# A change to a kernel

A Trainium2 kernel in raw Bass. Each change is traced through the code before it is run; then its result is given, and at the end why.

## The inputs

The reference program's inputs, by name, type and shape:

~~~text
x: float32 [3125, 256]
src: int32 [50000]
dst: int32 [50000]
edge_type_200: int32 [50000]
edge_type_8: int32 [50000]
L0_gnn_W1: float32 [256, 256]
L0_gnn_b1: float32 [256]
L0_gnn_W2: float32 [256, 256]
L0_gnn_b2: float32 [256]
L0_gnn_W3: float32 [256, 256]
L0_gnn_b3: float32 [256]
L1_gnn_weight: float32 [8, 256, 256]
L1_gnn_gamma: float32 [256]
L1_gnn_beta: float32 [256]
L2_gnn_W0_self: float32 [256, 256]
L2_gnn_W0_neigh: float32 [256, 256]
L2_gnn_b0: float32 [256]
L2_gnn_W1_self: float32 [256, 256]
L2_gnn_W1_neigh: float32 [256, 256]
L2_gnn_b1: float32 [256]
L2_gnn_W2_self: float32 [256, 256]
L2_gnn_W2_neigh: float32 [256, 256]
L2_gnn_b2: float32 [256]
L3_gnn_rel_emb: float32 [200, 256]
L3_gnn_weight_neighbor: float32 [256, 256]
L3_gnn_a: float32 [768, 1]
L3_gnn_W3: float32 [768, 768]
L3_gnn_loop_weight: float32 [256, 256]
L3_gnn_evolve_loop_weight: float32 [256, 256]
~~~

## The kernel

This version passes the check below. Parts that the changes do not touch are left out, as marked.

~~~python
import concourse.bass as bass
from concourse import mybir
from contextlib import ExitStack
F32 = mybir.dt.float32
BF16 = mybir.dt.bfloat16
F16 = mybir.dt.float16
I16 = mybir.dt.int16
I32 = mybir.dt.int32
ALU = mybir.AluOpType
ACT = mybir.ActivationFunctionType
AX = mybir.AxisListType
P = 128
N = 3125
D = 256
E = 50000
NT = -(-N // P)
# ... lines 17 to 29 left out
UN = 5
# ... lines 31 to 33 left out
        self.sem = ctx.enter_context(nc.semaphore(name))
# ... lines 35 to 38 left out
    def inc(self, ins, times=1):
# ... lines 40 to 48 left out
def edge_memory(nc, ctx, c, part):
# ... lines 50 to 62 left out
    c.xs = sb("xs", [P, UN, D])
# ... lines 64 to 66 left out
    c.bias = sb("bias", [P, 3, D])
# ... lines 68 to 79 left out
def allocate(nc, ctx, c):
    def sb(name, shape, dt=F32):
        return ctx.enter_context(nc.sbuf_tensor(name, shape, dt))
    def sem(name):
        return Count(ctx, nc, name)
# ... lines 85 to 92 left out
    c.ident = sb("ident", [P, P])
    c.ones = sb("ones", [P, P])
# ... lines 95 to 98 left out
    c.psum = [ctx.enter_context(nc.psum_tensor(f"bank{k}", [P, 512], F32)) for k in range(8)]
# ... lines 100 to 103 left out
    c.s_store = sem("stored")
# ... lines 105 to 109 left out
    c.s_scaled = sem("tile_scaled")
    c.s_tr = sem("tile_transposed")
    c.s_xt = sem("tile_xt_ready")
    c.s_lin = sem("tile_product_done")
    c.s_out = sem("tile_out_ready")
    c.s_odd = sem("odd_banks_out")
    c.s_slot = [sem(f"slot_stored{k}") for k in range(UN)]
    c.s_cols = sem("columns_staged")
    c.s_by = sem("scores_read_off")
    c.s_alpha = sem("alpha_ready")
    c.s_score = sem("scores_ready")
    c.s_rel = sem("relation_steps")
# ... lines 122 to 127 stand in the diff
    c.s_post = sem("tile_sum_ready")
    c.s_row = [sem(f"tile_loaded{k}") for k in range(2)]
    c.s_sent = [sem(f"tile_sent{k}") for k in range(2)]
    c.s_split = sem("groups_split")
    c.s_keep = sem("counts_kept")
    c.s_back = [sem(f"counts_loaded{k}") for k in range(NT // UN)]
    c.s_round = sem("counts_rounded")
# ... lines 135 to 138 left out
    c.planes = nc.dram_tensor("visit_planes", [6, P, NIP], F32, kind="Internal").ap()
    c.counts = nc.dram_tensor("count_matrix", [NT // UN, P, NT, UN * P], F16, kind="Internal").ap()
    c.rests = nc.dram_tensor("count_rests", [NT, P, NT * P], F16, kind="Internal").ap()
    c.xbuf = nc.dram_tensor("layer_input", [NT * P, D], F32, kind="Internal").ap()
    c.hbuf = [nc.dram_tensor(f"hidden{k}", [NT * P, D], F32, kind="Internal").ap() for k in range(2)]
    c.rec = nc.dram_tensor("edge_records", [EP, 4], I32, kind="Internal").ap()
    c.rtab = nc.dram_tensor("relation_table", [NT * P * NREL, D], F32, kind="Internal").ap()
    c.ltab = nc.dram_tensor("scored_table", [NT * P, D + 4], F32, kind="Internal").ap()
    c.tab = nc.dram_tensor("row_table", [NT * P, D], F32, kind="Internal").ap()
def phase_constants_and_planes(nc, c, p):
# ... lines 149 to 151 left out
    with nc.Block() as block:
        @block.gpsimd
        def _(pool):
# ... lines 155 to 163 left out
            ch.inc(nc.gpsimd.memset(c.ones[:, :], 1.0))
# ... lines 165 to 178 left out
        def _(dve):
# ... lines 180 to 182 left out
            ch.inc(v.tensor_scalar(c.ident[:, :], c.lane[:, :], p.part_no[:, 0:1], None, ALU.is_equal))
# ... lines 184 to 191 left out
            ch.step(v.tensor_tensor_scan(p.run[:, :, :].rearrange("p t j -> p (t j)"),
                                         p.zero[:, 0:1].broadcast_to([P, (NT + 1) * NC]), flat, 0.0,
                                         ALU.add, ALU.add))
# ... lines 195 to 198 left out
        def _(pe):
            pe.wait_ge(c.s_dve.sem, c.s_dve.n)
            nc.tensor.matmul(c.psum[0][:, 0:NT + 1], p.lower[:, :], p.cnt[:, :], start=True, stop=True)
            nc.tensor.matmul(c.psum[1][:, 0:NT + 1], c.ones[:, :], p.cnt[:, :], start=True, stop=True
                             ).then_inc(c.s_pe.sem, 1)
# ... lines 204 to 206 left out
    with nc.Block() as block:
        pe1 = c.s_pe.n
        @block.vector
        def _(dve):
# ... lines 211 to 214 left out
            ch.step(v.tensor_tensor_scan(p.base[:, 1:nb + 1], p.zero[:, 0:1].broadcast_to([P, nb]),
                                         c.psum[1][:, 0:nb], 0.0, ALU.add, ALU.add))
            ch.step(v.tensor_tensor(p.corr[:, :], p.base[:, 0:nb], c.psum[0][:, 0:nb], ALU.add))
            ch.step(v.tensor_tensor(p.corr[:, :], p.corr[:, :], p.before[:, 0:nb], ALU.subtract))
            ch.step(v.tensor_scalar(p.corr[:, :], p.corr[:, :], -1.0, None, ALU.add))
            ch.step(v.tensor_tensor(p.run[:, :, :], p.run[:, :, :],
                                    p.corr[:, :].unsqueeze(2).broadcast_to([P, nb, NC]), ALU.add))
            ch.step(v.tensor_tensor(p.run[:, :, :], p.run[:, :, :], p.inb[:, :, :], ALU.mult))
            ch.step(v.tensor_reduce(p.place[:, :], p.run[:, :, :].rearrange("p t j -> p j t"), AX.X, ALU.add))
# ... lines 224 to 227 left out
            ch.step(v.tensor_reduce(p.moved[:, 0:1], p.off[:, :], AX.X, ALU.add))
        @block.tensor
        def _(pe):
            pe.wait_ge(c.s_dve.sem, c.s_dve.n)
            nc.tensor.matmul(c.psum[2][:, 0:1], c.ones[:, :], p.moved[:, 0:1], start=True, stop=True
                             ).then_inc(c.s_pe.sem, 1)
    c.s_pe.n += 1
    with nc.Block() as block:
        dve1, pool1 = c.s_dve.n, c.s_pool.n
        @block.vector
        def _(dve):
            ch = Chain(dve, c.s_dve)
            ch.step(nc.vector.tensor_scalar(p.flag[:, 0:1], c.psum[2][:, 0:1], 1.0, None, ALU.min))
        @block.gpsimd
        def _(pool):
# ... lines 243 to 250 left out
            with pool.Else():
                with pool.Fori(0, NC) as j:
# ... lines 253 to 256 left out
                    nc.gpsimd.tensor_tensor(p.spare[:, 0:1], p.place_i[:, 0:1], p.place_i[:, 0:1], ALU.add)
# ... lines 258 to 260 left out
def phase_visits(nc, c, p):
# ... lines 262 to 266 left out
    with nc.Block() as block:
        @block.scalar
        def _(act):
            act.dma_start(tiles_view(c.xbuf), c.x[:, :, :]).then_inc(c.s_input.sem, 16)
        @block.gpsimd
        def _(pool):
            ch = Chain(pool, c.s_pool)
            ch.inc(nc.gpsimd.memset(p.last_dst[:, :], 0))
            ch.inc(nc.gpsimd.iota(p.visit_no[:, :], [[1, NIP]], base=0, channel_multiplier=0,
                                  allow_small_or_imprecise_dtypes=True))
            ch.inc(nc.gpsimd.iota(p.chunk_no[:, :], [[P, NQ]], base=0, channel_multiplier=1,
                                  allow_small_or_imprecise_dtypes=True))
        @block.sync
        def _(sp):
            sp.wait_ge(c.s_pool.sem, pool0 + 1)
            ends = c.rec.rearrange("(j e) k -> j (e k)", e=P)
            with nc.allow_non_contiguous_dma(reason="one word per chunk"):
                for q in range(NQ):
                    rows = P if q < NQ - 1 else tail
                    sp.dma_start(p.last_dst[0:rows, q:q + 1], ends[q * P:q * P + rows, 4 * (P - 1) + 1:4 * (P - 1) + 2]
                                 ).then_inc(c.s_load.sem, 16)
        @block.vector
        def _(dve):
# ... lines 290 to 301 left out
            with dve.Fori(1, NC // NLO // 2) as it:
                for s in range(2):
                    dve.wait_ge(c.s_pe.sem, pe0 + it * 2 + s)
                    onehots(it * 2 + 1 + s, (1 + s) % 2).then_inc(c.s_sel.sem, 1)
        @block.tensor
        def _(pe):
# ... lines 308 to 316 left out
            with pe.Fori(0, NC // NLO // 2) as it:
                for s in range(2):
                    pe.wait_ge(c.s_sel.sem, it * 2 + 2 + s)
# ... lines 320 to 344 left out
        def _(pe):
            pe.wait_ge(c.s_dve.sem, c.s_dve.n)
            for q in range(NQ):
                nc.tensor.matmul(c.psum[0][:, :], c.ones[:, :], p.gone[:, q, :],
                                 start=q == 0, stop=q == NQ - 1)
            ins = nc.tensor.matmul(c.psum[6][:, 0:1], c.ones[:, :], p.many[:, 0:1], start=True, stop=True)
            ins.then_inc(c.s_pe.sem, 1)
# ... lines 352 to 354 left out
        def _(dve):
            ch = Chain(dve, c.s_dve)
            v = nc.vector
            ch.inc(v.tensor_scalar(c.heavy[0:1, 0:1], c.psum[6][0:1, 0:1], 1.0, None, ALU.min))
            ch.step(v.tensor_scalar(p.chunk_row[:, :], c.psum[0][:, :], float(NC - 1), None, ALU.min))
            ch.step(v.tensor_tensor(p.tile_f[:, :], p.visit_no[:, :], p.chunk_row[:, :], ALU.subtract))
        @block.tensor
        def _(pe):
            pe.wait_ge(c.s_dve.sem, c.s_dve.n)
            for q in range(NQ):
                ins = nc.tensor.transpose(c.psum[1][:, q * P:(q + 1) * P], p.chunk_row[:, q * P:(q + 1) * P],
                                          c.ident[:, :])
            ins.then_inc(c.s_pe.sem, 1)
# ... lines 368 to 371 left out
        def _(dve):
            ch = Chain(dve, c.s_dve)
            ch.step(nc.vector.tensor_copy(p.chunk_of[:, :], c.psum[1][:, 0:NQ * P:P]))
            dve.wait_ge(c.s_fetch.sem, 16 * NQ)
            for k in range(4):
                ch.inc(nc.vector.tensor_copy(p.fetched_f[:, :, k, :],
                                             p.fetched[:, :, :].rearrange("p q (e k) -> p q e k", k=4)[:, :, :, k]))
        @block.gpsimd
        def _(pool):
            pool.wait_ge(c.s_dve.sem, dve1 + 1)
            rows = c.rec.rearrange("(j e) k -> j (e k)", e=P)
            for q in range(NQ):
                nc.gpsimd.indirect_dma_start(p.fetched[:, q, :], None, rows,
                                             bass.IndirectOffsetOnAxis(p.chunk_of[:, q:q + 1], 0)
                                             ).then_inc(c.s_fetch.sem, 16)
        @block.tensor
        def _(pe):
            pe.wait_ge(c.s_dve.sem, c.s_dve.n)
            for k in range(4):
                for q in range(NQ):
                    ins = nc.tensor.transpose(c.psum[2 + k][:, q * P:(q + 1) * P], p.fetched_f[:, q, k, :],
                                              c.ident[:, :])
            ins.then_inc(c.s_pe.sem, 1)
    c.s_pe.n += 1
    with nc.Block() as block:
# ... lines 397 to 427 left out
        def _(sp):
            sp.wait_ge(c.s_dve.sem, c.s_dve.n)
            for k, plane in enumerate((c.col_dst, p.src_plain, c.col_et)):
                sp.dma_start(c.planes[k, :, :], plane[:, :]).then_inc(c.s_store.sem, 16)
            for k, plane in enumerate((c.col_src, c.col_src8)):
                sp.dma_start(c.planes[3 + k, :, :].bitcast(I32), plane[:, :]).then_inc(c.s_store.sem, 16)
            sp.wait_ge(c.s_store.sem, c.s_store.n + 16 * 5)
            sp.wait_ge(c.s_input.sem, 16)
    c.s_store.n += 16 * 5
def phase_rsqrt(nc, c, out, inp, n):
    dve0, act0 = c.s_dve.n, c.s_scaled.n
    root, sq = c.root[:, 0:n], c.root[:, n:2 * n]
    with nc.Block() as block:
        @block.scalar
        def _(act):
            nc.scalar.activation(root, inp[:, :], ACT.Sqrt).then_inc(c.s_scaled.sem, 1)
        @block.vector
        def _(dve):
            ch = Chain(dve, c.s_dve)
            v = nc.vector
            dve.wait_ge(c.s_scaled.sem, act0 + 1)
# ... lines 449 to 474 left out
        p.before = sb("p_before", [P, NT + 2])
# ... lines 476 to 521 left out
def gather_groups(nc, c, pool, table, index, width):
    st0, mm0 = c.s_stage.n, c.s_mm.n
    def group(g, slot, first):
# ... lines 525 to 528 left out
        pool.wait_ge(c.s_stage.sem, g + (st0 + 1))
        nc.gpsimd.tensor_tensor(c.idle[:, 0:1], c.node_no[:, 0:1], c.node_no[:, 0:1], ALU.add)
# ... lines 531 to 536 left out
    with pool.Fori(1, NG // DEEP) as it:
        for slot in range(DEEP):
            group(it * DEEP + slot, slot, False)
def phase_edges(nc, c, m, table, index):
# ... lines 541 to 543 left out
    with nc.Block() as block:
        @block.gpsimd
        def _(pool):
            gather_groups(nc, c, pool, table, index, D)
        @block.vector
        def _(dve):
            def group(g, half, first):
                if not first:
# ... lines 552 to 556 left out
                if not (first and half == 0):
# ... lines 558 to 566 left out
            with dve.Fori(1, NG // 2) as it:
                for half in range(2):
                    group(it * 2 + half, half, False)
        @block.tensor
        def _(pe):
# ... lines 572 to 574 left out
            def group(g, slot, turn, first):
# ... lines 576 to 578 left out
                for j in range(GRP):
                    k = slot * GRP + j
                    pe.wait_ge(c.s_gat[k].sem, turn * 16 + (gat0[k] + 16))
                    if first and j == 0:
# ... lines 583 to 593 left out
            with pe.Fori(1, NG // DEEP) as it:
                for slot in range(DEEP):
                    group(it * DEEP + slot, slot, it, False)
        @block.scalar
        def _(act):
            for t in range(NT):
                end = act.value_load(c.ends[0:1, t:t + 1], min_val=1, max_val=NI)
                act.wait_ge(c.s_mm.sem, end + mm0)
                nc.scalar.copy(c.acc[:, t, 0:D], c.psum[0][:, 0:D]).then_inc(c.s_taken.sem, 1)
# ... lines 603 to 612 left out
        def _(sp):
            for dst, src in loads:
                sp.dma_start(dst, src).then_inc(c.s_load.sem, 16)
            sp.wait_ge(c.s_load.sem, c.s_load.n + 16 * len(loads))
# ... lines 617 to 619 left out
def each_tile(eng, body):
    with eng.Fori(0, NT // UN) as it:
        for s in range(UN):
            body(it * UN + s, s)
def tile_of(ap, t):
    return ap[:, bass.ds(t, 1), :].rearrange("p o d -> p (o d)")
def col_of(ap, t):
    return ap[:, bass.ds(t, 1)]
def phase_norm(nc, c, from_dram=None, loads=(), to_dram=None, magnitudes=False):
    groups = [slice(g * UN, (g + 1) * UN) for g in range(NT // UN)]
    row0 = [x.n for x in c.s_back]
    with nc.Block() as block:
# ... lines 632 to 642 left out
        def _(dve):
            v = nc.vector
            ch = Chain(dve, c.s_dve)
            for g, tiles in enumerate(groups):
                if from_dram is not None:
                    dve.wait_ge(c.s_back[g].sem, row0[g] + 32)
                ch.step(v.tensor_tensor(c.x[:, tiles, :], c.x[:, tiles, :], c.h[:, tiles, :], ALU.add))
# ... lines 650 to 655 left out
            ch.step(v.tensor_scalar(c.var[:, :], c.mv[:, :, 1], EPS, None, ALU.add))
# ... lines 657 to 664 left out
    with nc.Block() as block:
# ... lines 666 to 678 left out
        def _(sp):
            if to_dram is not None:
                whole = to_dram.shape[0] // P
                for g in range(len(groups)):
                    sp.wait_ge(c.s_dve.sem, dve0 + step * (g + 1))
                    tiles = slice(g * UN, min((g + 1) * UN, whole))
                    sp.dma_start(to_dram[tiles.start * P:tiles.stop * P, :].rearrange("(t p) d -> p t d", p=P),
                                 c.x[:, tiles, :]).then_inc(c.s_store.sem, 16)
                if whole < NT:
                    sp.dma_start(to_dram[whole * P:N, :], c.x[0:LAST, whole, :]).then_inc(c.s_store.sem, 16)
                sp.wait_ge(c.s_store.sem, c.s_store.n + 16 * parts)
    if to_dram is not None:
        c.s_store.n += 16 * parts
def phase_start(nc, c):
    with nc.Block() as block:
        @block.vector
        def _(dve):
            ch = Chain(dve, c.s_dve)
            ch.step(nc.vector.memset(c.x[:, NT - 1, :], 0.0))
            nc.vector.memset(c.valid[:, :], 0.0).then_inc(c.s_add.sem, 1)
        @block.gpsimd
        def _(pool):
            ch = Chain(pool, c.s_pool)
            ch.inc(nc.gpsimd.iota(c.node_no[:, :], [[0, P]], base=0, channel_multiplier=1,
                                  allow_small_or_imprecise_dtypes=True))
            ch.step(nc.gpsimd.iota(c.lane_r[:, :], [[1, R]], base=0, channel_multiplier=0,
                                   allow_small_or_imprecise_dtypes=True))
# ... lines 706 to 723 stand in the diff
                nc.scalar.copy(c.xt[:, s, :], banks_t[s]).then_inc(c.s_xt.sem, 1)
                if not early:
                    act.wait_ge(c.s_slot[s].sem, turn_of(t) * 16 + slot0[s])
                for q in range(0, QB, 2):
                    act.wait_ge(c.s_lin.sem, t * QB + (lin0 + q + 1))
                    nc.scalar.copy(rows[:, s, q * 512:(q + 1) * 512], c.psum[3 + q][:, :]).then_inc(c.s_out.sem, 1)
            unrolled(act, body)
        @block.vector
        def _(dve):
            def body(t, s, early):
                if not early:
                    dve.wait_ge(c.s_slot[s].sem, turn_of(t) * 16 + slot0[s])
                for q in range(1, QB, 2):
                    dve.wait_ge(c.s_lin.sem, t * QB + (lin0 + q + 1))
                    nc.vector.tensor_copy(rows[:, s, q * 512:(q + 1) * 512], c.psum[3 + q][:, :]
                                          ).then_inc(c.s_odd.sem, 1)
# ... lines 740 to 763 stand in the diff
                sp.wait_ge(c.s_out.sem, t * (QB // 2) + (out0 + QB // 2))
                sp.wait_ge(c.s_odd.sem, t * (QB // 2) + (c.s_odd.n + QB // 2))
                sp.dma_start(dram[t * P:(t + 1) * P, :], rows[:, s, :]).then_inc(c.s_slot[s].sem, 16)
            for t in range(NT):
                body(t, t % UN, False)
            for s in range(UN):
                sp.wait_ge(c.s_slot[s].sem, slot0[s] + 16 * (NT // UN))
    for s in (c.s_scaled, c.s_tr, c.s_xt):
        s.n += NT
    c.s_lin.n += NT * QB
    c.s_out.n += NT * QB // 2
# ... lines 775 to 781 left out
def unrolled(eng, body):
    Turn.now = 0
    for s in range(UN):
        body(s, s, True)
    with eng.Fori(1, NT // UN) as it:
        Turn.now = it
        for s in range(UN):
            body(it * UN + s, s, False)
def phase_batch_norm(nc, c):
    groups = [slice(g * UN, (g + 1) * UN) for g in range(NT // UN)]
    def add_up(data, tiles, tail):
        for t in range(tiles.start, tiles.stop):
            ins = nc.tensor.matmul(c.psum[0][:, 0:D], tail if t == NT - 1 else c.ones[:, :], data[:, t, :],
                                   start=t == 0, stop=t == NT - 1)
        return ins
    with nc.Block() as block:
        @block.tensor
        def _(pe):
            add_up(c.accd, slice(0, NT), c.ones[:, :]).then_inc(c.s_pe.sem, 1)
        @block.vector
        def _(dve):
            ch = Chain(dve, c.s_dve)
            ch.inc(nc.vector.tensor_scalar(c.valid[:, :], c.node_no[:, :], float(LAST), None, ALU.is_lt))
    c.s_pe.n += 1
    dve0 = c.s_dve.n
    with nc.Block() as block:
        @block.gpsimd
        def _(pool):
            for tiles in groups:
                ins = nc.gpsimd.tensor_tensor(c.x[:, tiles, :], c.x[:, tiles, :],
                                              c.bias[:, 1:2, :].broadcast_to([P, UN, D]), ALU.add)
                Chain(pool, c.s_pool).inc(ins)
        @block.vector
        def _(dve):
            v = nc.vector
            ch = Chain(dve, c.s_dve)
            ch.step(v.tensor_scalar(c.mean[:, :], c.psum[0][:, 0:D], 1.0 / N, None, ALU.mult))
            for tiles in groups:
                ch.step(v.tensor_tensor(c.accd[:, tiles, :], c.accd[:, tiles, :],
                                        c.mean[:, :].unsqueeze(1).broadcast_to([P, UN, D]), ALU.subtract))
                ch.inc(v.tensor_tensor(c.h[:, tiles, :], c.accd[:, tiles, :], c.accd[:, tiles, :], ALU.mult))
        @block.tensor
        def _(pe):
            for g, tiles in enumerate(groups):
                pe.wait_ge(c.s_dve.sem, dve0 + 2 * g + 3)
                ins = add_up(c.h, tiles, c.valid[:, :])
            ins.then_inc(c.s_pe.sem, 1)
    c.s_pe.n += 1
    with nc.Block() as block:
        @block.vector
        def _(dve):
            ch = Chain(dve, c.s_dve)
            ch.step(nc.vector.tensor_scalar(c.mean[:, :], c.psum[0][:, 0:D], 1.0 / N, EPS, ALU.mult, ALU.add))
    phase_rsqrt(nc, c, c.gain, c.mean, D)
    with nc.Block() as block:
        @block.vector
        def _(dve):
            v = nc.vector
            ch = Chain(dve, c.s_dve)
            ch.step(v.tensor_tensor(c.gain[:, :], c.gain[:, :], c.bias[:, 0, :], ALU.mult))
            for tiles in groups:
                ch.inc(v.tensor_tensor(c.h[:, tiles, :], c.accd[:, tiles, :],
                                       c.gain[:, :].unsqueeze(1).broadcast_to([P, UN, D]), ALU.mult))
def transpose_relations(nc, c, m):
    rest = R - P
    for k in range(2):
        nc.tensor.transpose(c.psum[0][:, k * D:k * D + P], m.rel[:, 0, k * P:(k + 1) * P], c.ident[:, :])
        ins = nc.tensor.transpose(c.psum[0][:, k * D + P:k * D + R], m.rel[0:rest, 1, k * P:(k + 1) * P],
                                  c.ident[0:rest, 0:rest])
# ... lines 851 to 853 left out
def phase_relation_scores(nc, c, m):
    pe0, act0 = c.s_pe.n, c.s_scaled.n
# ... lines 856 to 860 left out
    with nc.Block() as block:
        @block.vector
        def _(dve):
            v = nc.vector
            ch = Chain(dve, c.s_dve)
            for q in range(6):
                ch.step(v.tensor_tensor_reduce(out=c.h[:, 4:7, :].rearrange("p t d -> p (t d)"), in0=w3[:, q, :],
                                               in1=a_row, scale=1.0, scalar=0.0, op0=ALU.mult, op1=ALU.add,
# ... lines 869 to 872 left out
        def _(pe):
            transpose_relations(nc, c, m).then_inc(c.s_pe.sem, 1)
        @block.scalar
        def _(act):
            act.wait_ge(c.s_pe.sem, pe0 + 1)
            for k in range(2):
                ins = nc.scalar.copy(m.rel_t[:, k, :], c.psum[0][:, k * D:k * D + R])
            ins.then_inc(c.s_scaled.sem, 1)
    c.s_pe.n += 1
    c.s_scaled.n += 1
    with nc.Block() as block:
        @block.tensor
        def _(pe):
            for k in range(2):
                ins = nc.tensor.matmul(c.psum[1][:, 0:R], m.wide[:, k, :], m.rel_t[:, k, :], start=k == 0, stop=k == 1)
            ins.then_inc(c.s_pe.sem, 1)
        @block.vector
        def _(dve):
            ch = Chain(dve, c.s_dve)
            dve.wait_ge(c.s_pe.sem, c.s_pe.n + 1)
            ch.inc(nc.vector.tensor_copy(m.rel_score[:, :], c.psum[1][:, 0:R]))
            ch.inc(nc.vector.memset(m.by_rel[:, NI:NIP], 0.0))
    c.s_pe.n += 1
def phase_attention_weights(nc, c, m):
    pe0, act0 = c.s_pe.n, c.s_scaled.n
# ... lines 898 to 901 left out
    with nc.Block() as block:
# ... lines 903 to 915 left out
        def _(pe):
            transpose_relations(nc, c, m).then_inc(c.s_pe.sem, 1)
            pe.wait_ge(c.s_scaled.sem, act0 + 1)
# ... lines 919 to 925 left out
        def _(act):
            act.wait_ge(c.s_pe.sem, pe0 + 1)
            for k in range(2):
                ins = nc.scalar.copy(m.rel_t[:, k, :], c.psum[0][:, k * D:k * D + R])
            ins.then_inc(c.s_scaled.sem, 1)
    c.s_pe.n += 2
    c.s_scaled.n += 1
def phase_node_scores(nc, c, m):
    tr0, xt0, lin0, out0 = (s.n for s in (c.s_tr, c.s_xt, c.s_lin, c.s_out))
    banks = [c.psum[t][:, 0:D] for t in range(4)]
    with nc.Block() as block:
        @block.scalar
        def _(act):
            for t in range(NT):
                act.wait_ge(c.s_tr.sem, tr0 + t + 1)
                if t >= 4:
                    act.wait_ge(c.s_lin.sem, lin0 + t - 3)
                nc.scalar.copy(c.xt[:, t % 4, :], banks[t % 4]).then_inc(c.s_xt.sem, 1)
        @block.tensor
        def _(pe):
            def transposes(t):
                if t >= 4:
                    pe.wait_ge(c.s_xt.sem, xt0 + t - 3)
                for k in range(2):
                    ins = nc.tensor.transpose(banks[t % 4][:, k * P:(k + 1) * P], c.x[:, t, k * P:(k + 1) * P],
                                              c.ident[:, :])
                ins.then_inc(c.s_tr.sem, 1)
            def products(t):
                bank = c.psum[4 + t % 4]
                pe.wait_ge(c.s_xt.sem, xt0 + t + 1)
                if t >= 4:
                    pe.wait_ge(c.s_out.sem, out0 + t - 3)
# ... lines 958 to 963 left out
                ins.then_inc(c.s_lin.sem, 1)
# ... lines 965 to 971 left out
        def _(dve):
            for t in range(NT):
                bank = c.psum[4 + t % 4]
                dve.wait_ge(c.s_lin.sem, lin0 + t + 1)
                nc.vector.tensor_copy(m.dst_score[:, t * P:(t + 1) * P], bank[:, 0:P])
                nc.vector.tensor_copy(c.acc[:, t, D:D + 1], bank[:, P:P + 1]).then_inc(c.s_out.sem, 1)
        @block.sync
        def _(sp):
            for g in range(NT // UN):
                tiles = slice(g * UN, (g + 1) * UN)
                sp.wait_ge(c.s_out.sem, out0 + (g + 1) * UN)
                sp.dma_start(c.ltab.rearrange("(t p) d -> p t d", p=P)[:, tiles, :], c.acc[:, tiles, 0:D + 4]
                             ).then_inc(c.s_store.sem, 16)
            sp.wait_ge(c.s_store.sem, c.s_store.n + 16 * (NT // UN))
# ... lines 986 to 988 left out
def phase_attention_edges(nc, c, m):
# ... lines 990 to 993 left out
    with nc.Block() as block:
        @block.gpsimd
        def _(pool):
            gather_groups(nc, c, pool, c.ltab, c.col_src, D + 4)
        @block.scalar
        def _(act):
            def relations(g, half, first):
                if not first:
                    act.wait_ge(c.s_mm.sem, g * GRP + (mm0 - GRP))
                for j in range(GRP):
                    nc.scalar.activation(m.rel_hot[:, half * GRP + j, :], m.lane_r[:, :], ACT.Square,
                                         bias=c.col_et[:, bass.ds(g * GRP + j, 1)]).then_inc(c.s_rel.sem, 1)
                act.wait_ge(c.s_rel.sem, g * GRP + (rel0 + GRP))
                hot = m.rel_hot[:, half * GRP:(half + 1) * GRP, :]
                nc.scalar.activation(hot, hot, ACT.Relu, bias=c.ones[:, 0:1], scale=-1.0).then_inc(c.s_hot.sem, 1)
# ... lines 1009 to 1011 left out
            def take(g, first):
                word = act.value_load(c.words[0:1, bass.ds(g, 1)], min_val=0, max_val=NT << GRP)
                with act.If((word & ((1 << GRP) - 1)) != 0):
                    tile = word >> GRP
                    for j in range(1 if first else 0, GRP):
                        begins = (word >> j) & 1
                        with act.If(begins == 1):
                            act.wait_ge(c.s_mm.sem, g * GRP + (mm0 + j))
                            into = c.acc[:, bass.ds(within_tiles(tile), 1), :].rearrange("p o d -> p (o d)")
                            nc.scalar.copy(into, c.psum[0][:, 0:D + R]).then_inc(c.s_taken.sem, 1)
# ... lines 1022 to 1034 left out
            nc.scalar.copy(c.acc[:, NT - 1, :], c.psum[0][:, 0:D + R]).then_inc(c.s_taken.sem, 1)
# ... lines 1036 to 1083 left out
        def _(pe):
            def products(j, slot, start):
                sel, k = c.sel[:, (slot % 2) * GRP + j, :], slot * GRP + j
                nc.tensor.matmul(c.psum[0][:, 0:D], sel, c.gat[:, k, 0:D], start=start, stop=False,
                                 skip_group_check=True)
                nc.tensor.matmul(c.psum[0][:, D:D + R], sel, m.rel_hot[:, (slot % 2) * GRP + j, :], start=False,
                                 stop=False, skip_group_check=True).then_inc(c.s_mm.sem, 1)
# ... lines 1091 to 1126 left out
def phase_attention_linear(nc, c, m):
    sc0, tr0, xt0, lin0, out0, dve0 = (s.n for s in (c.s_scaled, c.s_tr, c.s_xt, c.s_lin, c.s_out, c.s_dve))
    rest = R - P
    banks = [(c.psum[0], c.psum[1], c.psum[2], c.psum[3]), (c.psum[4], c.psum[5], c.psum[6], c.psum[7])]
    with nc.Block() as block:
        @block.vector
        def _(dve):
# ... lines 1134 to 1136 left out
            first = c.s_dve.n
            for t in range(NT):
                b = banks[t % 2]
                if t >= 2:
                    dve.wait_ge(c.s_tr.sem, tr0 + t - 1)
                dve.wait_ge(c.s_lin.sem, lin0 + t + 1)
                v.tensor_scalar(c.tmp[:, t % 2, :], b[2][:, 0:D], 0.0, None, ALU.max).then_inc(c.s_dve.sem, 1)
                dve.wait_ge(c.s_dve.sem, first + 2 * t + 1)
                v.scalar_tensor_tensor(c.h[:, t, :], b[3][:, 0:D], c.has_in[:, t:t + 1], c.tmp[:, t % 2, :],
                                       ALU.mult, ALU.add).then_inc(c.s_dve.sem, 1)
                dve.wait_ge(c.s_dve.sem, first + 2 * t + 2)
                v.scalar_tensor_tensor(c.h[:, t, :], b[3][:, D:2 * D], m.no_in[:, t:t + 1], c.h[:, t, :],
                                       ALU.mult, ALU.add).then_inc(c.s_out.sem, 1)
            c.s_dve.n += 2 * NT
        @block.scalar
        def _(act):
            for t in range(NT):
                b = banks[t % 2]
                if t >= 2:
                    act.wait_ge(c.s_lin.sem, lin0 + t - 1)
                act.wait_ge(c.s_tr.sem, tr0 + t + 1)
                nc.scalar.copy(m.xt3[:, t % 2, 0:2 * D], b[0][:, :])
                nc.scalar.copy(m.xt3[:, t % 2, 2 * D:3 * D], b[1][:, 0:D]).then_inc(c.s_xt.sem, 1)
        @block.tensor
        def _(pe):
            def transposes(t):
                b = banks[t % 2]
                if t >= 2:
                    pe.wait_ge(c.s_xt.sem, xt0 + t - 1)
# ... lines 1166 to 1171 left out
                ins.then_inc(c.s_tr.sem, 1)
            def products(t):
                b = banks[t % 2]
                pe.wait_ge(c.s_xt.sem, xt0 + t + 1)
                if t >= 2:
                    pe.wait_ge(c.s_out.sem, out0 + t - 1)
# ... lines 1178 to 1185 left out
                ins.then_inc(c.s_lin.sem, 1)
# ... lines 1187 to 1203 left out
def phase_build_counts(nc, c):
# ... lines 1205 to 1216 left out
    with nc.Block() as block:
        @block.sync
        def _(sp):
            for dst, k in ((col_dst, 0), (col_src, 1)):
                sp.dma_start(dst, c.planes[k, :, :]).then_inc(c.s_load.sem, 16)
            for k, (dst, src) in enumerate(counts_parts(c)):
                sp.wait_ge(c.s_taken.sem, tak0 + NB * UN * (k + 1))
                sp.dma_start(dst, src).then_inc(c.s_keep.sem, 16)
        @block.gpsimd
        def _(pool):
            nc.gpsimd.iota(lane16, [[1, NT * P]], base=0, channel_multiplier=0,
                           allow_small_or_imprecise_dtypes=True).then_inc(c.s_pool.sem, 1)
        @block.vector
        def _(dve):
            dve.wait_ge(c.s_load.sem, load0 + 32)
            dve.wait_ge(c.s_pool.sem, pool0 + 1)
            def group(g, half, first):
                if not (first and half < 2):
# ... lines 1235 to 1239 left out
                for j in range(GS):
                    if not (first and half == 0 and j < RING):
# ... lines 1242 to 1246 left out
            with dve.Fori(1, NG // 2) as it:
                for half in range(2):
                    group(it * 2 + half, half, False)
        @block.tensor
        def _(pe):
# ... lines 1252 to 1262 left out
            def products(j, half, start, ended):
# ... lines 1264 to 1271 left out
            def group(g, half, first):
# ... lines 1273 to 1275 left out
                for j in range(GS):
                    pe.wait_ge(c.s_hot.sem, g * GS + (hot0 + j + 1))
                    if first and j == 0:
                        products(j, half, True, None)
                        continue
                    begins = (word >> j) & 1
                    with pe.If(begins == 1):
                        with pe.If(heavy == 1):
                            leave_rest(within_tiles(tile))
                        products(j, half, True, tile)
                    with pe.Else():
                        products(j, half, False, None)
# ... lines 1288 to 1290 left out
            with pe.Fori(1, NG // 2) as it:
                for half in range(2):
                    group(it * 2 + half, half, False)
# ... lines 1294 to 1296 left out
        def _(act):
            heavy = act.value_load(c.heavy[0:1, 0:1], min_val=0, max_val=1)
            def bank(b, buf):
                n = min(per_bank, NT - b * per_bank)
                return nc.scalar.copy(buf[:, b * per_bank:b * per_bank + n, :],
# ... lines 1302 to 1325 left out
def phase_split(nc, c, source, loads, reload=False):
    RG = UN
    ring = c.raw[:, 1280:1280 + 2 * RG * D].rearrange("p (s t d) -> p s t d", s=2, t=RG)
    load0, dve0, pe0, act0, spl0 = (x.n for x in (c.s_load, c.s_dve, c.s_pe, c.s_scaled, c.s_split))
    row0 = [x.n for x in c.s_row]
    turns = NT // RG
    with nc.Block() as block:
# ... lines 1333 to 1344 left out
        def _(pe):
            pe.wait_ge(c.s_dve.sem, dve0 + 1)
            nc.tensor.transpose(c.psum[7][0:1, 0:P], c.biggest[:, 0:1], c.ident[:, :]).then_inc(c.s_pe.sem, 1)
            pe.wait_ge(c.s_dve.sem, dve0 + 2)
            nc.tensor.matmul(c.psum[6][:, 0:1], c.ones[0:1, :], c.biggest[0:1, 1:2], start=True, stop=True
                             ).then_inc(c.s_pe.sem, 1)
        @block.vector
        def _(dve):
# ... lines 1353 to 1361 left out
            ch.inc(v.tensor_scalar(c.scale_i[:, 1:2], c.scale_i[:, 0:1], -float(14 << 23), None, ALU.add))
            ch.step(v.tensor_scalar(c.scale_i[:, 2:3], c.scale_i[:, 0:1], -1.0, float(268 << 23), ALU.mult, ALU.add))
            for g in range(turns):
                dve.wait_ge(c.s_scaled.sem, act0 + g + 1)
# ... lines 1366 to 1369 left out
        def _(act):
            act.wait_ge(c.s_dve.sem, dve0 + 6)
            for g in range(turns):
                act.wait_ge(c.s_row[g % 2].sem, row0[g % 2] + 16 * (g // 2 + 1))
                nc.scalar.activation(c.hs[:, g * RG:(g + 1) * RG, 0:D], ring[:, g % 2, :, :], ACT.Copy,
                                     scale=c.scale_i[:, 2:3].bitcast(F32)).then_inc(c.s_scaled.sem, 1)
# ... lines 1376 to 1380 left out
    c.s_scaled.n += turns
# ... lines 1382 to 1384 left out
FIRST, CONV, CONV_LAST, SAGE, SAGE_LAST = range(5)
def phase_dense(nc, c, kind, layer, source, target):
    sage = kind in (SAGE, SAGE_LAST)
    sums = kind != FIRST
    linear = kind != CONV_LAST
    own = kind == FIRST or sage
# ... lines 1391 to 1394 left out
    bias = raw[:, 1024:1280]
    at = 1280
    row, tmp, y = ring(at, D), ring(at + 2 * D, D), ring(at + 4 * D, D)
    xt, out = ring(at + 6 * D, 2 * D), ring(at + 10 * D, D)
    scaled = tmp if kind == FIRST else row
    NK = 4 if sage else 2
    agg0, half0, post0, xs0, tr0, xt0, lin0, out0 = (x.n for x in (
        c.s_agg, c.s_half, c.s_post, c.s_scaled, c.s_tr, c.s_xt, c.s_lin, c.s_out))
# ... lines 1403 to 1408 stand in the diff
    ready, ready0 = (c.s_low, low0) if sage else (c.s_scaled, xs0)
    factor = {CONV: c.dinv, CONV_LAST: c.dinv, SAGE: c.ideg, SAGE_LAST: c.ideg, FIRST: c.dinv}[kind]
    with nc.Block() as block:
        @block.gpsimd
        def _(pool):
            if sums:
                heavy = pool.value_load(c.heavy[0:1, 0:1], min_val=0, max_val=1)
# ... lines 1416 to 1421 left out
        def _(dve):
# ... lines 1423 to 1427 left out
            def post(m):
                dve.wait_ge(c.s_half.sem, half0 + m + 1)
                if m >= 2:
                    if not linear:
                        dve.wait_ge(c.s_sent[m % 2].sem, sent0[m % 2] + 16 * (m // 2))
                    else:
                        dve.wait_ge(c.s_tr.sem if sage else c.s_scaled.sem, (tr0 if sage else xs0) + m - 1)
                v.scalar_tensor_tensor(y[:, m % 2, :], c.psum[m % 2][:, D:2 * D], c.factor[:, m:m + 1],
                                       tmp[:, m % 2, :], ALU.mult, ALU.add).then_inc(c.s_low.sem, 1)
                if not sage:
                    dve.wait_ge(c.s_low.sem, low0 + m + 1)
                    v.tensor_tensor(y[:, m % 2, :], y[:, m % 2, :], bias, ALU.add
                                    ).then_inc(c.s_post.sem, 1)
            for m in range(NT + 2):
                if sums and m < NT:
                    post(m)
                k = m - 2
                if linear and k >= 0:
                    dve.wait_ge(c.s_lin.sem, lin0 + k + 1)
# ... lines 1447 to 1455 stand in the diff
        @block.scalar
        def _(act):
            for m in range(NT + 1):
                if reload and 1 <= m + 1 < NT // UN:
                    src, dst = counts_parts(c)[m + 1]
                    act.dma_start(dst, src).then_inc(c.s_back[m + 1].sem, 16)
                if sums and m < NT:
# ... lines 1463 to 1465 left out
                    elif m >= 2:
# ... lines 1467 to 1469 left out
                if m < NT and linear and not sage:
                    if kind == FIRST:
# ... lines 1472 to 1474 left out
                    if m >= 2:
                        act.wait_ge(c.s_tr.sem, tr0 + m - 1)
                    nc.scalar.activation(scaled[:, m % 2, :], (row if kind == FIRST else y)[:, m % 2, :], ACT.Copy,
                                         scale=c.dinv[:, m:m + 1]).then_inc(c.s_scaled.sem, 1)
                k = m - 1
                if linear and k >= 0:
                    act.wait_ge(c.s_tr.sem, tr0 + k + 1)
                    if k >= 2:
                        act.wait_ge(c.s_lin.sem, lin0 + k - 1)
                    nc.scalar.copy(xt[:, k % 2, 0:NK * P], c.psum[2 + k % 2][:, 0:NK * P]).then_inc(c.s_xt.sem, 1)
        @block.tensor
        def _(pe):
            if sums:
                heavy = pe.value_load(c.heavy[0:1, 0:1], min_val=0, max_val=1)
            def aggregate(m, slot, first):
                if not first:
                    pe.wait_ge(c.s_low.sem, m + (low0 - 1))
                    pe.wait_ge(c.s_half.sem, m + (half0 - 1))
                def add(lhs, k, start=False):
                    return nc.tensor.matmul(c.psum[slot][:, :], lhs, c.hs[:, k, :], start=start, stop=False,
                                            skip_group_check=True)
                for k in range(NT - 1):
                    add(c.at[:, k, bass.ds(m * P, P)], k, k == 0)
                with pe.If(heavy == 1):
                    pe.wait_ge(c.s_rest.sem, m * 16 + (rest0 + 16))
                    for k in range(NT):
                        ins = add(c.rest[:, k * P:(k + 1) * P], k)
                    ins.then_inc(c.s_rest_used.sem, 1)
                ins = add(c.at[:, NT - 1, bass.ds(m * P, P)], NT - 1)
                if not sage:
# ... lines 1505 to 1508 left out
            def transposes(m, slot, first):
                if own and sage:
                    pe.wait_ge(c.s_row[slot].sem, row_turn(m) * 16 + row0[slot] + 16)
                pe.wait_ge(ready.sem, m + (ready0 + 1))
                if not first:
                    pe.wait_ge(c.s_xt.sem, m + (xt0 - 1))
                for k in range(NK):
                    src = (row if k < 2 else y) if sage else scaled
                    ins = nc.tensor.transpose(c.psum[2 + slot][:, k * P:(k + 1) * P],
                                              src[:, slot, (k % 2) * P:(k % 2 + 1) * P], c.ident[:, :])
                ins.then_inc(c.s_tr.sem, 1)
            def product(m, slot, first):
                pe.wait_ge(c.s_xt.sem, m + (xt0 + 1))
                if not first:
                    pe.wait_ge(c.s_out.sem, m + (out0 - 1))
# ... lines 1524 to 1533 stand in the diff
            def step(m, early):
                if sums and m < NT:
                    aggregate(m, m % 2, m < 2)
                if linear and 1 <= m <= NT:
                    transposes(m - 1, (m - 1) % 2, m - 1 < 2)
                if linear and m >= 2:
                    product(m - 2, m % 2, m - 2 < 2)
            def loop_step(base, it, s):
                m = it * 2 + (base + s)
# ... lines 1543 to 1545 left out
                if linear:
                    Turn.now = it + (base + s - 1) // 2
                    transposes(it * 2 + (base + s - 1), 1 - par, False)
                    product(it * 2 + (base + s - 2), par, False)
# ... lines 1550 to 1556 left out
            with pe.Fori(0, (NT - BASE) // 2) as it:
                for s in range(2):
                    loop_step(BASE, it, s)
# ... lines 1560 to 1562 left out
        def _(sp):
            def load(m):
                if m >= 2:
                    sp.wait_ge((c.s_tr if sage else c.s_scaled).sem, (tr0 if sage else xs0) + m - 1)
                sp.dma_start(row[:, m % 2, :], source[m * P:(m + 1) * P, :]).then_inc(c.s_row[m % 2].sem, 16)
            def send(m):
                if linear:
                    sp.wait_ge(c.s_out.sem, out0 + m + 1)
# ... lines 1571 to 1578 left out
                    load(m + 1)
                if linear and m >= 2:
                    send(m - 2)
                if not linear and m < NT:
                    send(m)
            for k in range(2):
                sp.wait_ge(c.s_sent[k].sem, sent0[k] + 16 * ((NT + 1 - k) // 2))
# ... lines 1586 to 1591 stand in the diff
            x.n += NT
        if not sage:
            c.s_post.n += NT
        c.s_dve.n += 1
    if linear:
        for x in (c.s_tr, c.s_xt, c.s_lin, c.s_out):
            x.n += NT
        if not sage:
            c.s_scaled.n += NT
# ... lines 1601 to 1608 left out
def phase_spill(nc, c, pairs):
    with nc.Block() as block:
        @block.sync
        def _(sp):
            for dst, src in pairs:
                sp.dma_start(dst, src).then_inc(c.s_store.sem, 16)
            sp.wait_ge(c.s_store.sem, c.s_store.n + 16 * len(pairs))
    c.s_store.n += 16 * len(pairs)
# ... lines 1617 to 1619 left out
    ins = c.ins
# ... lines 1621 to 1635 left out
            def _(sp):
                sp.wait_ge(c.s_keep.sem, 16 * len(counts_parts(c)))
# ... lines 1638 to 1641 left out
def layer_relations(nc, c):
    ins = c.ins
    with ExitStack() as ctx:
# ... lines 1645 to 1654 left out
        phase_norm(nc, c, (c.xbuf, c.hbuf[1]),
# ... lines 1656 to 1659 left out
                   [(c.bias[:, 0, :], row_of(ins["L1_gnn_gamma"])), (c.bias[:, 1, :], row_of(ins["L1_gnn_beta"]))])
# ... lines 1661 to 1666 left out
def layer_sage(nc, c):
    ins = c.ins
    with ExitStack() as ctx:
        dense_memory(nc, ctx, c, "sage")
        w, b = weights_view(c), bias_view(c)
        for k in range(3):
# ... lines 1673 to 1677 left out
            phase_dense(nc, c, SAGE if k < 2 else SAGE_LAST, k, source, target)
# ... lines 1679 to 1712 left out
def build(nc, ins, out, stage=3):
    c = Core()
    c.ins = ins
    with ExitStack() as ctx:
        allocate(nc, ctx, c)
        with ExitStack() as first:
            edge_memory(nc, first, c, "prep")
# ... lines 1720 to 1726 left out
def kernel(**inputs):
# ... lines 1728 to 1734 left out
    for name in inputs:
        a = _np.ascontiguousarray(inputs[name])
        arrays[f"in_{name}"] = a
        args[short.get(name, name)] = nc.dram_tensor(f"in_{name}", a.shape, _mybir.dt.from_np(a.dtype),
                                                     kind="ExternalInput").ap()
    out = nc.dram_tensor("out_0", (N, D), _mybir.dt.float32, kind="ExternalOutput").ap()
# ... lines 1741 to 1743 left out
~~~

## The check

Each version is built for the chip and then run in the instruction-level simulator with its race detector on. The run must end, and the outputs must be finite and agree with the reference within bounds. A version can fail by a data race, a semaphore race, a deadlock, NaN or inf, wrong values, a read of memory that it has not written, or a refusal by the build. The simulator fills memory that was never written with NaN and refuses most reads of bytes that still belong to an earlier tile. The race detector takes semaphore waits and drains, with what follows from them, as order. Queue order serves between TensorE's matmuls and transposes, except in the row-tile case below; on another engine it does not order a compute instruction's write after an earlier compute instruction's read, whatever the distance. It also counts as data races, when nothing orders them, two engines on one PSUM bank and 32-partition quadrant, reads included; two matmuls from different row tiles of one tiling mode into one bank and quadrant; and two Pool instructions in which different Q7 cores both read or both write the same 16 partitions, the cores being counted from each operand's start partition. A wait on an engine's compute instruction covers its earlier compute instructions. Most reads of SBUF or PSUM bytes last written under another tensor's name are refused, padding included.

## Change 1, to the kernel above

~~~diff
--- before.py
+++ after.py
@@ -122,6 +122,8 @@
     c.s_hot = sem("source_onehots_ready")
     c.s_visit = sem("visits_counted")
     c.s_taken = sem("banks_taken")
+    c.s_biased = sem("tile_biased")
+    c.s_clipped = sem("tile_clipped")
     c.s_agg = sem("tile_aggregated")
     c.s_half = sem("tile_high_part")
     c.s_low = sem("tile_low_part")
@@ -706,18 +708,22 @@
     c.s_add.n += 1
 def phase_relation_table(nc, c):
     QB = NREL * D // 512
-    sc0, tr0, xt0, lin0, out0, st0 = (s.n for s in (c.s_scaled, c.s_tr, c.s_xt, c.s_lin, c.s_out, c.s_store))
+    sc0, tr0, xt0, lin0, out0 = (s.n for s in (c.s_scaled, c.s_tr, c.s_xt, c.s_lin, c.s_out))
     slot0 = [s.n for s in c.s_slot]
-    banks_t = [c.psum[s // 2][:, (s % 2) * D:(s % 2 + 1) * D] for s in range(UN)]
+    banks_t = [c.psum[0][:, 0:D], c.psum[1][:, 0:D], c.psum[2][:, 0:D], c.psum[7][:, 0:D], c.psum[1][:, D:2 * D]]
     rows = c.acc[:, :, :].rearrange("p t d -> p (t d)")[:, 0:UN * NREL * D].rearrange("p (s n) -> p s n", s=UN)
     dram = c.rtab.rearrange("(n r) d -> n (r d)", r=NREL)
     with nc.Block() as block:
+        @block.gpsimd
+        def _(pool):
+            def body(t, s, early):
+                if not early:
+                    pool.wait_ge(c.s_tr.sem, t + (tr0 + 1 - UN))
+                nc.gpsimd.tensor_copy(c.xs[:, s, :], tile_of(c.x, t)).then_inc(c.s_scaled.sem, 1)
+            unrolled(pool, body)
         @block.scalar
         def _(act):
             def body(t, s, early):
-                if not early:
-                    act.wait_ge(c.s_tr.sem, t + (tr0 + 1 - UN))
-                nc.scalar.copy(c.xs[:, s, :], tile_of(c.x, t)).then_inc(c.s_scaled.sem, 1)
                 act.wait_ge(c.s_tr.sem, t + (tr0 + 1))
                 if not early:
                     act.wait_ge(c.s_lin.sem, t * QB + (lin0 + QB * (1 - UN)))
@@ -740,24 +746,36 @@
             unrolled(dve, body)
         @block.tensor
         def _(pe):
-            def body(t, s, early):
+            def transposes(t, s, early):
                 pe.wait_ge(c.s_scaled.sem, t + (sc0 + 1))
                 if not early:
                     pe.wait_ge(c.s_xt.sem, t + (xt0 + 1 - UN))
                 for k in range(2):
-                    ins = nc.tensor.transpose(banks_t[s][:, k * P:(k + 1) * P], c.xs[:, s, k * P:(k + 1) * P],
-                                              c.ident[:, :])
+                    ins = nc.tensor.transpose(banks_t[s][:, k * P:(k + 1) * P],
+                                              c.xs[:, s, k * P:(k + 1) * P], c.ident[:, :])
                 ins.then_inc(c.s_tr.sem, 1)
+            def products(t, s, first):
                 pe.wait_ge(c.s_xt.sem, t + (xt0 + 1))
                 for q in range(QB):
-                    if not (early and s == 0):
+                    if not first:
                         done = (c.s_out, out0) if q % 2 == 0 else (c.s_odd, c.s_odd.n)
                         pe.wait_ge(done[0].sem, t * (QB // 2) + (done[1] + q // 2 + 1 - QB // 2))
                     for k in range(2):
                         ins = nc.tensor.matmul(c.psum[3 + q][:, :], c.xt[:, s, k * P:(k + 1) * P],
                                                c.w[:, k, q * 512:(q + 1) * 512], start=k == 0, stop=k == 1)
                     ins.then_inc(c.s_lin.sem, 1)
-            unrolled(pe, body)
+            transposes(0, 0, True)
+            for t in range(UN):
+                transposes(t + 1, (t + 1) % UN, t + 1 < UN)
+                products(t, t, t == 0)
+            with pe.Fori(1, NT // UN - 1) as it:
+                for s in range(UN):
+                    transposes(it * UN + (s + 1), (s + 1) % UN, False)
+                    products(it * UN + s, s, False)
+            for t in range(NT - UN, NT):
+                if t + 1 < NT:
+                    transposes(t + 1, (t + 1) % UN, False)
+                products(t, t % UN, False)
         @block.sync
         def _(sp):
             def body(t, s, early):
@@ -1403,6 +1421,7 @@
     row0, sent0 = [x.n for x in c.s_row], [x.n for x in c.s_sent]
     dve0 = c.s_dve.n
     low0 = c.s_low.n
+    bias0, clip0 = c.s_biased.n, c.s_clipped.n
     rest0, used0, back0 = c.s_rest.n, c.s_rest_used.n, [x.n for x in c.s_back]
     reload = kind == SAGE and layer == 0
     BASE = 7
@@ -1447,9 +1466,14 @@
                     if k >= 2:
                         dve.wait_ge(c.s_sent[k % 2].sem, sent0[k % 2] + 16 * (k // 2))
                     p = c.psum[4 + k % 2][:, 0:D]
+                    if sage:
+                        v.tensor_tensor(out[:, k % 2, :], p, bias, ALU.add).then_inc(c.s_biased.sem, 1)
+                        dve.wait_ge(c.s_biased.sem, bias0 + k + 1)
+                        p = out[:, k % 2, :]
                     if kind == SAGE:
-                        v.tensor_scalar(out[:, k % 2, :], p, 0.0, None, ALU.max)
-                    else:
+                        v.tensor_scalar(p, p, 0.0, None, ALU.max).then_inc(c.s_clipped.sem, 1)
+                        dve.wait_ge(c.s_clipped.sem, clip0 + k + 1)
+                    elif not sage:
                         v.tensor_copy(out[:, k % 2, :], p)
                     v.tensor_reduce(c.amax[:, k:k + 1], p, AX.X, ALU.max, apply_absolute_value=True
                                     ).then_inc(c.s_out.sem, 1)
@@ -1524,10 +1548,7 @@
                 for k in range(NK):
                     ins = nc.tensor.matmul(c.psum[4 + slot][:, 0:D], xt[:, slot, k * P:(k + 1) * P],
                                            w[:, k % 2, (k // 2) * D:(k // 2 + 1) * D],
-                                           start=k == 0, stop=not sage and k == NK - 1)
-                if sage:
-                    ins = nc.tensor.matmul(c.psum[4 + slot][:, 0:D], c.ones[0:1, :], bias[0:1, :],
-                                           start=False, stop=True)
+                                           start=k == 0, stop=k == NK - 1)
                 ins.then_inc(c.s_lin.sem, 1)
             def row_turn(m):
                 return Turn.now if not isinstance(m, int) else m // 2
@@ -1586,6 +1607,10 @@
     if reload:
         for x in c.s_back:
             x.n += 16
+    if sage:
+        c.s_biased.n += NT
+    if kind == SAGE:
+        c.s_clipped.n += NT
     if sums:
         c.s_rest.n += 16 * NT
         for x in (c.s_agg, c.s_half, c.s_low, c.s_rest_used):
~~~

### Trace

1. The hunks in order.
- Hunk 1 adds the semaphores `s_biased` and `s_clipped`.
- Hunk 2 drops `st0` and remaps `banks_t` to bank 0 low, bank 1 low, bank 2 low, bank 7 low and bank 1 high for s = 0..4. It moves the copy `c.x` → `c.xs` and its `s_tr` wait from ACT to Pool.
- Hunk 3 splits the PE body into `transposes` and `products`, with `transposes(t+1)` issued before `products(t)`. It touches `s_scaled`, `s_xt`, `s_tr`, `s_out`, `s_odd`, `s_lin` and banks 3+q.
- Hunk 4 records `bias0` and `clip0`.
- Hunk 5 has DVE add `bias` from `psum[4 + k % 2]` into `out`, clip `out` in place, and reduce `amax` from `out`.
- Hunk 6 removes the bias matmul and sets `stop` on `k == NK - 1`.
- Hunk 7 advances `s_biased.n` and `s_clipped.n` by NT.

2. Constants. NT = 25, UN = 5. NREL is left out. `col_src8` points to NREL = 8, which gives QB = 4 and product banks 3, 4, 5, 6. Is bank 7 free for slot 3? `c.psum` has eight banks, so 3+q ≤ 7. The `QB // 2` counts per engine need an even QB, so QB ≤ 4 and products stop at bank 6. Bank 7 is free of products.

3. The Pool copy. Both operands are SBUF fp32 on all 128 partitions from partition 0, which is legal for GpSimd, and each Q7 core stays on its own 16 partitions.
- Write after read on `xs[:, s]`: tile 5 waits `s_tr >= tr0 + 1` (the transposes of tile 0), and tile 24 waits `tr0 + 20` (tile 19).
- PE reads behind `pe.wait_ge(c.s_scaled.sem, t + (sc0 + 1))`.
- Pool is now the only incrementer of `s_scaled` in this block, 25 times, matching `s.n += NT`.
- The writers of `c.x` sit in earlier blocks. The wait removed from ACT travelled with the copy.

4. PE coverage.
- Prologue: T0, T1, P0, T2, P1, T3, P2, T4, P3, T5, P4, with T5 not early.
- `Fori(1, 4)` runs it = 1..3 and gives T6..T20 and P5..P19.
- The tail gives T21..T24 and P20..P24.
- Each tile appears once. The slot of T(it·5+s+1) is (s+1) % 5, which equals its tile number mod 5.
- `first` is true only for t = 0, the same as the old `early and s == 0`.

5. Deadlock? ACT runs C(t), the copy out of `banks_t[s]`, behind `s_tr >= tr0+t+1`, and then the even-q copies behind `s_lin`. P(t) needs C(t) and the output copies of tile t−1. Those need only P(t−1), which is already issued. T(t+1) needs C(t−4) and the Pool copy of t+1, which needs T(t−4). Every wait points backwards, so no cycle forms.

6. Bank sharing between T(t+1) on PE and C(t) on ACT. These two are now unordered, because T(t+1) is issued before P(t)'s wait `s_xt >= xt0+t+1` and itself waits only `t + (xt0 + 1 - UN)`. What orders T(t+1) is P(t−1), issued before it, with its wait on C(t−1). The banks of consecutive tiles decide the matter:
- T1 bank 1, C0 bank 0.
- T2 bank 2, C1 bank 1.
- T3 bank 7, C2 bank 2.
- T4 bank 1 high, C3 bank 7.
- T5 bank 0, C4 bank 1.
- T6 bank 1 low, C5 bank 0.
- T24 bank 1 high, C23 bank 7.

No consecutive pair shares a bank.

7. Slots 1 and 4 share bank 1. The Trainium skill, "PSUM — Partial Sum Buffer", states that two engines on one bank and quadrant collide even at different columns, so the disjoint halves do not help.
- T4 against C1: T4 is issued after P2, which waited `s_xt >= xt0 + 3`, so C1 has completed.
- T6 against C4: the loop's first trip issues T6 after P4, which waited `s_xt >= xt0 + 5`, the increment carried by C4 itself. This distance of two is the tightest, and the wait closes it.
- C4 against T6 in the other direction, and C6 against T9: T9 follows P7, which waited `xt0 + 8`.
- T21, first in the tail, follows P19, which waited `xt0 + 20`, the increment of C19.

Nothing accumulates in bank 1, so a transpose that clears the written bits leaves the other half's data readable.

8. Product banks and `xt`. T never touches banks 3..6, and the waits of P on `s_out` and `s_odd` are unchanged. C(t) overwrites `xt[:, s]` behind `s_lin >= t*QB + lin0 + QB*(1-UN)`, which is P(t−5) complete. The `s_tr` count stays one per tile in tile order. Bank 7 was last used in an earlier block, and T3 writes columns 0:256 before C3 reads them.

9. The dropped `st0`. The printed lines of `phase_relation_table` use `s_slot` for stores and never `st0`. Lines 775 to 781 are left out.

10. The DVE tail for sage, at k = 0, 2 and 24.
- The add takes one PSUM input and one SBUF input, all fp32, which is legal.
- It writes `out[:, k % 2]` after `s_lin >= lin0+k+1` and, for k ≥ 2, after `s_sent` covers the store of k−2.
- Does it overwrite `out` while the reduce of k−2 still reads it, now that the reduce reads `out`? Queue order does not settle that. The store of k−2 waited `s_out >= out0 + m + 1`, the increment on that reduce, and the add waits on the store's `s_sent`. The chain closes it.
- The clip follows `s_biased >= bias0+k+1`. The reduce follows `s_clipped`, or `s_biased` for SAGE_LAST.
- The store reads `out` after `s_out`, which covers the earlier DVE writes.
- PE reuses bank 4+slot after `s_out >= m + out0 - 1`, which comes later than the add's PSUM read.

11. Is `bias` filled on all 128 partitions for sage? The removed matmul read only `bias[0:1, :]`, while the add reads `raw[:, 1024:1280]` in full. The non-sage `post` adds the whole `bias` to `y`, and `layer_sage` takes `bias_view(c)`. The sage load itself lies in lines 1673 to 1677, which are left out, along with its wait.

12. Values. `out` is relu(product + bias) for SAGE and product + bias for SAGE_LAST, as before. `amax` for SAGE now comes from the clipped tile, which is the data that is stored and later scaled, so it still bounds that data. The counters are 25 increments each, under the same conditions as hunk 7. For non-sage kinds `stop` and the copy branch are as before. The total number of semaphores cannot be formed from the printed lines, and the growth is two.

13. Weighing. No printed line gives a fault. The riskiest new access is T6 writing bank 1 low soon after C4 reads bank 1 high, closed by `pe.wait_ge(c.s_xt.sem, t + (xt0 + 1))` in `products(4)`, which is issued before T6. The remaining doubt is the unprinted sage bias load. The forecast is a pass.

Verdict before the run: it passes the check (chance of passing: 80 in 100).

### Result

The version passed the check.

## Why change 1 passed

A near version failed with a data race:

~~~text
PsumBankConflict: PSUM bank conflict (core 0): Activation READ(bank0) and the earlier PE WRITE(bank0) both use PSUM bank 0, partitions 0-31, and nothing orders them: the earlier instruction is PE instruction #13085 and engine Activation is only synchronized with PE instructions through #13083.
Prior Instruction I-17366 :  PE Matmult out=[dt.float32@bank0_set+384:[[512, 128], [1, 128]]] in=[dt.float32@ident_set:[[128, 128], [1, 128]], dt.float32@xs_rel_set+384:[[1280, 128], [1, 128]]] start_tensor_calc=True stop_tensor_calc=True is_transpose=True tile_size=(128, 128) tile_position=(0, 0)  update:S[tile_transposed]++1
[cut]
~~~

From that version to this one:

~~~diff
--- before.py
+++ after.py
@@ -711,5 +711,5 @@
     sc0, tr0, xt0, lin0, out0 = (s.n for s in (c.s_scaled, c.s_tr, c.s_xt, c.s_lin, c.s_out))
     slot0 = [s.n for s in c.s_slot]
-    banks_t = [c.psum[s // 2][:, (s % 2) * D:(s % 2 + 1) * D] for s in range(UN)]
+    banks_t = [c.psum[0][:, 0:D], c.psum[1][:, 0:D], c.psum[2][:, 0:D], c.psum[7][:, 0:D], c.psum[1][:, D:2 * D]]
     rows = c.acc[:, :, :].rearrange("p t d -> p (t d)")[:, 0:UN * NREL * D].rearrange("p (s n) -> p s n", s=UN)
     dram = c.rtab.rearrange("(n r) d -> n (r d)", r=NREL)
~~~

The weak point is the PE reordering: `transposes(t + 1, ...)` is now issued before `products(t, ...)`, so it writes PSUM while ACT may still read `banks_t[s]` of tile t. The deciding rule is in the Trainium skill, "PSUM — Partial Sum Buffer", and the message applies it: two engines on one bank and quadrant collide even at disjoint columns.

The near version kept `c.psum[s // 2]`, which puts slots 0 and 1 both in bank 0. I-17366 writes `bank0_set+384` from `xs_rel_set+384`; 384 = 256 + 128 is slot 1, k = 1. ACT is synchronized only through #13083, two instructions before #13085. That fits tile 0's last transpose, so the reader is likely tile 0's `nc.scalar.copy(c.xt[:, s, :], banks_t[s])`.

The original kernel had the same map. There tile t+1's transposes followed `pe.wait_ge(c.s_xt.sem, t + (xt0 + 1))` of tile t, which ordered them after the copy.

The new `banks_t` cycles through banks 0, 1, 2, 7, 1, so neighbouring tiles never share a bank. Bank 1 recurs at distances three and two. Tile 6's transposes follow `products(4, ...)`, whose wait for `xt0 + 5` is met by tile 4's copy. No run on a chip is shown.

The trace in hindsight. One clause is false: step 5 says the output copies of a tile need only its products, but from tile 5 on they also wait on `c.s_slot[s]`, the store of the tile five earlier. That wait points backwards too, so the conclusion of no cycle holds. Steps 6 and 7 decided it: step 6 listed the banks of neighbouring tiles, including tile 1 against tile 0, the pair that likely failed in the near version, and step 7 closed bank 1 with the wait for `xt0 + 5`.

Step 2 guessed NREL = 8, but its bound QB ≤ 4 stands without that guess. Steps 3, 8, 9, 11 and 12 rested partly on left-out lines. For the simulator run, the pass settles three doubts: the sage `bias` is filled on all 128 partitions before the add, `st0` is not needed, and two more semaphores fit.

To carry over. When a change moves a PE write for tile t+1 ahead of the wait on tile t's PSUM copy, list the bank of each slot. Check that neighbouring tiles use different banks, not merely different columns, and that each repeated bank has an earlier PE wait on its last reader.
